# A change to a kernel

A Trainium2 kernel in Tile for eight cores. Each change is traced through the code before it is run; then its result is given, and at the end why.

## The inputs

From the reference program:

~~~python
kernel_name = 'mk_macaron_d1_jaxref_r8_68ff08'
_drawn_inputs = setup_float32
def setup_float32(seed: int=0):
    np.random.seed(seed)
    _w = jnp.asarray
    def _L0_attn_setup():
        import jax, jax.numpy as jnp
        import numpy as np
        D_MODEL = 128
        N_HEADS = 16
        D_K = D_MODEL // N_HEADS
        THETA = 10000.0
        def _rope(x, pos):
            half = D_K // 2
            inv_freq = THETA ** (-jnp.arange(0, half, dtype=jnp.float32) * 2.0 / D_K)
            ang = pos[:, None].astype(jnp.float32) * inv_freq[None, :]
            cos, sin = (jnp.cos(ang), jnp.sin(ang))
            x1, x2 = (x[..., 0::2], x[..., 1::2])
            r1 = x1 * cos - x2 * sin
            r2 = x1 * sin + x2 * cos
            out = jnp.stack([r1, r2], axis=-1).reshape(x.shape)
            return out
        key = jax.random.key(0)
        ks = jax.random.split(key, 5)
        b, s = (4, 256)
        sc = 1.0 / np.sqrt(D_MODEL)
        return {'x': jax.random.normal(ks[0], (b, s, D_MODEL), dtype=jnp.float32), 'Wq': jax.random.normal(ks[1], (D_MODEL, D_MODEL), dtype=jnp.float32) * sc, 'Wk': jax.random.normal(ks[2], (D_MODEL, D_MODEL), dtype=jnp.float32) * sc, 'Wv': jax.random.normal(ks[3], (D_MODEL, D_MODEL), dtype=jnp.float32) * sc, 'Wo': jax.random.normal(ks[4], (D_MODEL, D_MODEL), dtype=jnp.float32) * sc}
    _L0_attn_in = _L0_attn_setup()
    def _L0_ffn_setup():
        import jax, jax.numpy as jnp
        import numpy as np
        B, S, D, F, E = (4, 256, 128, 512, 8)
        LN_EPS = 1e-05
        key = jax.random.key(0)
        ks = jax.random.split(key, 6)
        sc = 0.02
        return {'x': jax.random.normal(ks[0], (B, S, D), dtype=jnp.float32), 'Wr': jax.random.normal(ks[1], (D, E), dtype=jnp.float32) * sc, 'br': jnp.zeros((E,), jnp.float32), 'ln_g': jnp.ones((D,), jnp.float32), 'ln_b': jnp.zeros((D,), jnp.float32), 'W1': jax.random.normal(ks[2], (E, D, F), dtype=jnp.float32) * sc, 'b1': jnp.zeros((E, F), jnp.float32), 'W2': jax.random.normal(ks[3], (E, F, D), dtype=jnp.float32) * sc, 'b2': jnp.zeros((E, D), jnp.float32)}
    _L0_ffn_in = _L0_ffn_setup()
    _d = {'L0_attn_x': _L0_attn_in['x'], 'L0_attn_Wq': _L0_attn_in['Wq'], 'L0_attn_Wk': _L0_attn_in['Wk'], 'L0_attn_Wv': _L0_attn_in['Wv'], 'L0_attn_Wo': _L0_attn_in['Wo'], 'L0_ffn_Wr': _L0_ffn_in['Wr'], 'L0_ffn_br': _L0_ffn_in['br'], 'L0_ffn_ln_g': _L0_ffn_in['ln_g'], 'L0_ffn_ln_b': _L0_ffn_in['ln_b'], 'L0_ffn_W1': _L0_ffn_in['W1'], 'L0_ffn_b1': _L0_ffn_in['b1'], 'L0_ffn_W2': _L0_ffn_in['W2'], 'L0_ffn_b2': _L0_ffn_in['b2']}
    _x0 = _d['L0_attn_x']
    _d['L0_attn_x'] = jax.random.normal(jax.random.fold_in(jax.random.key(0), 1), (4, 1024, 128), dtype=_x0.dtype)
    del _x0
    return _d
def setup_float32(seed=0):
    import zlib
    import numpy as np
    out = dict(_drawn_inputs(seed))
    spreads = {'L0_ffn_br': (0.0, 0.381),
     'L0_ffn_ln_g': (1.0, 0.6),
     'L0_ffn_ln_b': (0.0, 0.8),
     'L0_ffn_b1': (0.0, 0.8),
     'L0_ffn_b2': (0.0, 0.452)}
    factors = {'L0_ffn_Wr': 2.753, 'L0_ffn_W1': 4.869, 'L0_ffn_W2': 3.81}
    for name, (base, spread) in spreads.items():
        noise = np.random.default_rng([zlib.crc32(name.encode()), seed]).standard_normal(out[name].shape)
        drawn = base * np.exp(spread * noise) if base else spread * noise
        out[name] = jnp.asarray(drawn.astype(out[name].dtype))
    for name, factor in factors.items():
        out[name] = (out[name] * factor).astype(out[name].dtype)
    return out
def setup_inputs():
    return {k: jnp.asarray(v).astype(jnp.bfloat16) for k, v in setup_float32(0).items()}
~~~

## The kernel

This version passes the check below. Parts that the changes do not touch are left out, as marked.

~~~python
import numpy as np
import ml_dtypes
import concourse.bass as bass
import concourse.tile as tile
from concourse import mybir
from concourse.replica_groups import get_cc_xor_peer_info
BF = mybir.dt.bfloat16
F32 = mybir.dt.float32
I32 = mybir.dt.int32
A = mybir.AluOpType
F = mybir.ActivationFunctionType
X = mybir.AxisListType.X
# ... lines 13 to 17 left out
SCALE = 1.0 / float(np.sqrt(8.0))
SAFE = 75.0
def input_shard_spec():
    return {"L0_attn_x": (("core_a", "core_b"), None, None)}
def _tables():
# ... lines 23 to 26 left out
    cf = np.concatenate([ident, ident - 1.0 / 128.0, desc, hblk], axis=1)
    m16 = np.repeat(hblk[:, :, None], 64, axis=2).reshape(128, 1024)
    cb = np.concatenate([ident, m16, hblk @ hblk.T], axis=1).astype(ml_dtypes.bfloat16)
# ... lines 30 to 44 left out
    return cf, cb, sel, core.astype(ml_dtypes.bfloat16)
# ... lines 46 to 52 left out
    live = []
# ... lines 54 to 86 left out
def kernel(tc, ins, outs):
    nc = tc.nc
    out = outs[0]
    x_in = ins["L0_attn_x"]
# ... lines 91 to 95 left out
    PS = bass.MemoryType.PSUM
    with (
        tc.tile_pool(name="const", bufs=1) as cp,
        tc.tile_pool(name="work", bufs=2) as wp,
        tc.tile_pool(name="pp", bufs=12) as ppool,
        tc.tile_pool(name="psS", bufs=2, space=PS) as psS,
        tc.tile_pool(name="psO", bufs=1, space=PS) as psO,
        tc.tile_pool(name="psM", bufs=3, space=PS) as psM,
    ):
# ... lines 105 to 114 left out
        nc.scalar.dma_start(out=wr_b[:], in_=ins["L0_ffn_Wr"][:, :])
        cf = cp.tile([128, 280], F32, name="cf")
        nc.scalar.dma_start(out=cf[:], in_=cf_d[:, :])
        warm2 = cp.tile([128, 1], F32, name="warm2")
        nc.scalar.activation(warm2[:], warm[:], F.Exp)
# ... lines 120 to 122 left out
        nc.gpsimd.dma_start(out=gb_b[:, 0:1], in_=ins["L0_ffn_ln_g"][:].rearrange("(p o) -> p o", o=1))
        nc.gpsimd.dma_start(out=gb_b[:, 1:2], in_=ins["L0_ffn_ln_b"][:].rearrange("(p o) -> p o", o=1))
        br_b = cp.tile([128, 8], BF, name="br_b")
        nc.gpsimd.dma_start(out=br_b[:], in_=ins["L0_ffn_br"][:].partition_broadcast(128))
        nc.gpsimd.dma_start(out=sel[0:8, :], in_=sel_d[:, :])
        b1r = cp.tile([128, 512], BF, name="b1r")
        nc.gpsimd.memset(b1r[:], 0.0)
        b2r = cp.tile([8, 128], BF, name="b2r")
        dum = cp.tile([128, 512], BF, name="dum")
# ... lines 132 to 146 stand in the diff
            )
        ct = cp.tile([128, 1088], BF, name="ct")
        nc.sync.dma_start(out=ct[:], in_=core_d[bass.ds(cpar, 1), :, :].rearrange("o p f -> (o p) f"))
        nc.sync.dma_start(out=cb[:, 128:1280], in_=cb_d[:, 128:1280])
        identf = cf[:, 0:128]
        cmat = cf[:, 128:256]
        desc8 = cf[:, 256:264]
        hblk = cf[:, 264:280]
        identb = cb[:, 0:128]
# ... lines 156 to 162 left out
        one4 = cp.tile([128, 1], F32, name="one4")
        nc.vector.memset(one4[:], 1.0)
        powd = cp.tile([128, 1], F32, name="powd")
        nc.gpsimd.tensor_tensor(out=powd[:], in0=one4[:], in1=nhalf[:, 0:1], op=A.pow)
        ln2 = cp.tile([128, 1], F32, name="ln2")
        nc.vector.memset(ln2[:], float(np.log(2.0)))
        QK = [cp.tile([128, 2, 3, 64], BF, name=f"QK{t}") for t in range(4)]
        V = [cp.tile([128, 2, 16, 9], BF, name=f"V{t}") for t in range(4)]
        G = [cp.tile([128, 8, 128], BF, name=f"G{t}") for t in range(4)]
        x1 = [cp.tile([128, 128], F32, name=f"x1_{t}") for t in range(4)]
# ... lines 173 to 177 left out
        nc.scalar.copy(wr[:], wr_b[:])
        gb = cp.tile([128, 2], F32, name="gb")
        nc.scalar.copy(gb[:], gb_b[:])
        br = cp.tile([128, 8], F32, name="br")
        nc.scalar.copy(br[:], br_b[:])
        def dummy(n):
            dp = psO.tile([128, 512], F32, name="dp", tag="o")
            for _ in range(n):
                nc.tensor.matmul(dp[:], lhsT=dum[:, 0:128], rhs=dum[:], start=True, stop=True)
            return 512 * n
        def bankM():
            return psM.tile([128, 512], F32, name="bm", tag="m")
        def router(lps, sc, nt):
            small = lambda nm: wp.tile([128, nt, 8], F32, name=nm, tag=f"{nm}{nt}")
            bc = lambda ap: ap.unsqueeze(2).to_broadcast([128, nt, 8])
# ... lines 193 to 202 left out
            ohg = small("ohg")
            if nt == 1:
                nc.vector.scalar_tensor_tensor(out=L2[:, 0, :], in0=lps[:, 0, :], scalar=sc, in1=br[:], op0=A.mult, op1=A.add)
                nc.vector.reduce_max(out=mx[:], in_=L2[:], axis=X)
                nc.vector.scalar_tensor_tensor(out=val[:, 0, :], in0=L2[:, 0, :], scalar=mx[:], in1=desc8, op0=A.is_equal, op1=A.mult)
                nc.vector.reduce_max(out=m2[:], in_=val[:], axis=X)
                nc.vector.tensor_scalar(out=oh[:, 0, :], in0=val[:, 0, :], scalar1=m2[:], scalar2=None, op0=A.is_equal)
            else:
                L = small("L")
                nc.vector.tensor_tensor(out=L[:], in0=lps, in1=bc(sc), op=A.mult)
                nc.vector.tensor_tensor(out=L2[:], in0=L[:], in1=br[:].unsqueeze(1).to_broadcast([128, nt, 8]), op=A.add)
                nc.vector.reduce_max(out=mx[:], in_=L2[:], axis=X)
                eq = small("eq")
                nc.vector.tensor_tensor(out=eq[:], in0=L2[:], in1=bc(mx[:]), op=A.is_equal)
                nc.vector.tensor_tensor(out=val[:], in0=eq[:], in1=desc8.unsqueeze(1).to_broadcast([128, nt, 8]), op=A.mult)
                nc.vector.reduce_max(out=m2[:], in_=val[:], axis=X)
                nc.vector.tensor_tensor(out=oh[:], in0=val[:], in1=bc(m2[:]), op=A.is_equal)
            def gate():
                nc.gpsimd.tensor_tensor(out=ex[:], in0=L2[:], in1=bc(mx[:]), op=A.subtract)
                nc.scalar.activation(ex2[:], ex[:], F.Exp, bias=ln2[:])
                nc.vector.reduce_sum(out=ssum[:], in_=ex2[:], axis=X)
                nc.vector.reciprocal(out=rs[:], in_=ssum[:])
                nc.vector.tensor_tensor(out=ohg[:], in0=oh[:], in1=bc(rs[:]), op=A.mult)
                nc.gpsimd.tensor_tensor(out=ghb[:], in0=oh[:], in1=bc(rs[:]), op=A.mult)
                return ohg
            def gate_t(gT):
                gp = psM.tile([8, 512], BF, name="gtp", tag="m")
                for i in range(nt):
                    nc.tensor.transpose(gp[:, i * 128 : i * 128 + 128], ghb[:, i, :], identb)
                nc.vector.tensor_copy(out=gT, in_=gp[:, 0 : nt * 128])
# ... lines 233 to 238 stand in the diff
            N = nt * 128
            per = 512 // N
            if hpool is psS:
                hb = psS.tile([128, 4, N], F32, name="hps", tag="S")
                hv = [hb[:, c, :] for c in range(4)]
            else:
                bks = [bankM() for _ in range(4 // per)]
                hv = [bks[c // per][:, (c % per) * N : (c % per) * N + N] for c in range(4)]
            u = N * 0.0005
            yield (0.0, 4 * u)
            for c in range(4):
                nc.tensor.matmul(hv[c], lhsT=b1r[:, c::4], rhs=ohT, start=(c % per == 0), stop=False, skip_group_check=True)
            for e in range(8):
                if pre is not None:
                    yield from pre(e)
                if e == 6 and gate_t is not None:
                    yield (0.0, 0.1 * nt)
                    gate_t()
                t = yield (0.0, 4 * u)
                for c in range(4):
                    nc.tensor.matmul(hv[c], lhsT=w1[e // 2][:, e % 2, c::4], rhs=xm_of(e), start=False, stop=(e == 7), skip_group_check=True)
            hs = wp.tile([128, 4, N], BF, name="hs", tag=f"hs{nt}")
            for k in range(4 // per):
                src = hv[k * per].rearrange("p n -> p n") if per == 1 else None
                if hpool is psS:
# ... lines 264 to 266 left out
                if act and k % 2 == 0:
                    nc.scalar.activation(hs[:, k * per : k * per + per, :], src, F.Relu)
                else:
                    nc.vector.tensor_scalar(out=hs[:, k * per : k * per + per, :], in0=src, scalar1=0.0, scalar2=None, op0=A.max)
            rdy = t + 4 * u + (1.0 if act or nt == 1 else 1.6)
            for i in range(nt):
                sl = slice(i * 128, i * 128 + 128)
                ysel = wp.tile([128, 8, 128], BF, name="ysel")
                for hf in range(2):
# ... lines 276 to 288 stand in the diff
            yb = bankM()[:, 0:128]
            nc.tensor.matmul(yb, lhsT=gTi, rhs=b2r[:], start=True, stop=False)
            for e in range(8):
# ... lines 292 to 297 stand in the diff
        nc.gpsimd.memset(ohT2[:], 0.0)
        gT1 = cp.tile([8, 512], BF, name="gT1")
        def front():
            dummy(9)
            wps = bankM()
            nc.tensor.matmul(wps[:, 0:8], lhsT=cmat, rhs=wr[:], start=True, stop=True)
            wrc = cp.tile([128, 2, 8], BF, name="wrc")
            nc.scalar.copy(wrc[:, 0, :], wps[:, 0:8])
            xtp = psS.tile([128, 4, 128], BF, name="xtp", tag="S")
            for i in range(4):
                nc.tensor.transpose(xtp[:, i, :], xall[:, i, :], identb)
            xT = cp.tile([128, 512], BF, name="xT")
            nc.scalar.copy(xT[:], xtp[:].rearrange("p a b -> p (a b)"))
            mv = wp.tile([128, 4, 2], F32, name="mv4")
            ab = wp.tile([128, 2, 4], F32, name="ab4")
            rr = wp.tile([128, 2, 4], F32, name="rr4")
            sts = wp.tile([128, 4, 6], F32, name="st4")
            for i in range(4):
                nc.vector.bn_stats(out=sts[:, i, :], in_=xall[:, i, :])
            for i in range(4):
                nc.vector.bn_aggr(out=mv[:, i, :], in_=sts[:, i, :])
            nc.vector.tensor_scalar(out=ab[:, 0, :], in0=mv[:, :, 1], scalar1=EPS, scalar2=None, op0=A.add)
            nc.gpsimd.tensor_tensor(out=rr[:, 0, :], in0=ab[:, 0, :], in1=nhalf[:, 0:4], op=A.pow)
# ... lines 321 to 327 stand in the diff
                    nc.tensor.matmul(lps[:, i, :], lhsT=xT[:, i * 128 : i * 128 + 128], rhs=wrc[:, k, :], start=(k == 0), stop=(k == 1))
            dummy(10)
            oh, gate, gate_t = router(lps, rr[:, 0, :], 4)
            nb = wp.tile([128, 4], F32, name="nb4")
            nc.gpsimd.tensor_tensor(out=nb[:], in0=mv[:, :, 0], in1=rr[:, 1, :], op=A.mult)
            nbn = wp.tile([128, 4], F32, name="nbn4")
            nc.gpsimd.tensor_scalar(out=nbn[:], in0=nb[:], scalar1=-1.0, scalar2=None, op0=A.mult)
            zc = cp.tile([128, 4, 128], BF, name="zc")
            for i in range(2):
                nc.scalar.activation(zc[:, i, :], xall[:, i, :], F.Identity, bias=nbn[:, i : i + 1], scale=rr[:, 1, i : i + 1])
            for i in range(2, 4):
# ... lines 339 to 344 stand in the diff
            nc.vector.tensor_copy(out=ohT1[0:8, :], in_=otp[:].rearrange("p a b -> p (a b)"))
            xnT = cp.tile([128, 512], BF, name="xnT4")
            ztp = psS.tile([128, 4, 128], BF, name="ztp", tag="S")
            for i in range(4):
                nc.tensor.transpose(ztp[:, i, :], zc[:, i, :], identb)
            for i in range(2):
                nc.scalar.activation(xnT[:, 256 * i : 256 * i + 256], ztp[:, 2 * i : 2 * i + 2, :].rearrange("p a b -> p (a b)"), F.Identity, bias=gb[:, 1:2], scale=gb[:, 0:1])
            dummy(6)
            mk = cp.tile([128, 4, 512], BF, name="mk4")
            def masks(e):
                if e == 0:
                    for k in range(3):
                        yield from mask1(k)
                elif e + 2 < 8:
                    yield from mask1(e + 2)
            def mask1(e):
                yield (0.0, 0.3)
                mp = bankM()
                nc.tensor.matmul(mp[:], lhsT=sel[:, e * 128 : e * 128 + 128], rhs=ohT1[:], start=True, stop=True)
                if e % 2 == 0:
                    nc.vector.tensor_tensor(out=xm1[:, e, :], in0=mp[:], in1=xnT[:], op=A.mult)
                else:
# ... lines 367 to 400 stand in the diff
            nc.vector.bn_aggr(out=mv[:], in_=st[:])
            ab = wp.tile([128, 1], F32, name="ab2")
            nc.vector.tensor_scalar(out=ab[:], in0=mv[:, 1:2], scalar1=EPS, scalar2=None, op0=A.add)
            rr = wp.tile([128, 1], F32, name="rr2")
            nc.gpsimd.tensor_tensor(out=rr[:], in0=ab[:], in1=nhalf[:, 0:1], op=A.pow)
            xa = wp.tile([128, 128], BF, name="xa")
            nc.vector.tensor_scalar(out=xa[:], in0=x1[t][:], scalar1=mv[:, 0:1], scalar2=rr[:, 0:1], op0=A.subtract, op1=A.mult)
            now = yield (now + 2.0, 0.1)
            xps = psM.tile([128, 128], BF, name="xps", tag="m")
            nc.tensor.transpose(xps[:], xa[:], identb)
            xaT = wp.tile([128, 128], BF, name="xaT")
            nc.scalar.copy(xaT[:], xps[:])
            now = yield (now + 0.6, 0.45)
            qk = psM.tile([128, 4, 128], F32, name="qk", tag="m")
            for i in range(4):
                nc.tensor.matmul(qk[:, i, :], lhsT=wT[:, i, :], rhs=xaT[:], start=True, stop=True)
            vp = psM.tile([64, 2, 128], F32, name="vp", tag="m")
            for hb in range(2):
                nc.tensor.matmul(vp[:, hb, :], lhsT=xaT[:, 64 * hb : 64 * hb + 64], rhs=wT[:, 4, :], start=True, stop=True)
            sq = wp.tile([128, 128], BF, name="sq")
            nc.scalar.activation(sq[:], qk[:, 0, :], F.Square)
            sqs[t] = sq
            ev["sq", t] = now + 0.45 + 0.5
            t1 = wp.tile([128, 2, 128], F32, name="t1")
            t2 = wp.tile([128, 2, 128], F32, name="t2")
            cos = ct[:, t * 128 : t * 128 + 128].unsqueeze(1).to_broadcast([128, 2, 128])
            sin = ct[:, 512 + t * 128 : 640 + t * 128].unsqueeze(1).to_broadcast([128, 2, 128])
            nc.vector.tensor_tensor(out=t1[:], in0=qk[:, 0:2, :], in1=cos, op=A.mult)
            nc.vector.tensor_tensor(out=t2[:], in0=qk[:, 2:4, :], in1=sin, op=A.mult)
            nc.vector.tensor_tensor(out=QK[t][:, :, 0:2, :].rearrange("p h a j -> p a h j"), in0=t1[:].rearrange("p a (h j) -> p a h j", h=2),
                in1=t2[:].rearrange("p a (h j) -> p a h j", h=2), op=A.add)
            nc.scalar.copy(V[t][0:64, :, :, 0:8], vp[:].rearrange("p s (h d) -> p s h d", d=8))
            for arm in tc.SwitchCoreId([POOL], n=128):
                pi = _peer(arm, (arm.logical % 8) ^ 1)
                kw = dict(remote_sem=cc.sems[t], pid=pi.peer_pid, routing_id=pi.peer_routing_id, dma_engine_mask=pi.peer_dma_mask)
                for hb in range(2):
                    cc.remote_dma(QK[t][:, hb, 2, :], QK[t][:, hb, 1, :], **kw)
                cc.remote_dma(V[t][64:128], V[t][0:64], **kw)
            ev["own", t] = now + 0.45 + 1.0
            ev["kv", t] = now + 0.45 + 1.2 + 2.5
        hblkb = cp.tile([128, 16], BF, name="hblkb")
# ... lines 442 to 448 stand in the diff
            nc.vector.tensor_scalar(out=gc[:], in0=gp, scalar1=1.0e3, scalar2=-1.0e3, op0=A.min, op1=A.max)
            gs = cp.tile([128, 128], BF, name="gs")
            nc.gpsimd.tensor_tensor(out=gs[:], in0=gc[:], in1=bmask, op=A.mult)
            now = yield (now + 1.2, 0.1)
            g2 = bankM()[:, 0:128]
            nc.tensor.matmul(g2, lhsT=gs[:], rhs=gs[:], start=True, stop=True)
            g2s = cp.tile([128, 128], BF, name="g2s")
            nc.vector.tensor_copy(out=g2s[:], in_=g2)
            now = yield (now + 0.8, 0.1)
            g4 = bankM()[:, 0:128]
# ... lines 459 to 462 left out
            nc.gpsimd.tensor_tensor(out=g8[:], in0=g4s[:], in1=g4s[:], op=A.mult)
            rsum = cp.tile([128, 1], F32, name="rsum")
            nc.vector.reduce_sum(out=rsum[:], in_=g8[:], axis=X)
            now = yield (now + 2.5, 0.1)
            hp = bankM()
            nc.tensor.matmul(hp[0:16, 0:1], lhsT=hblk, rhs=rsum[:], start=True, stop=True)
            tr8 = cp.tile([16, 1], F32, name="tr8")
            nc.vector.tensor_copy(out=tr8[:], in_=hp[0:16, 0:1])
            root = cp.tile([16, 1], F32, name="root")
# ... lines 472 to 478 stand in the diff
        mxs = cp.tile([16, 4], F32, name="mxs")
        def guard(half):
            for t in (2 * half, 2 * half + 1):
                now = yield (at_ev(("sq", t)), 0.07)
                nps = bankM()[0:16, 0:128]
                nc.tensor.matmul(nps, lhsT=hblkb[:], rhs=sqs[t][:], start=True, stop=True)
                nc.vector.reduce_max(out=mxs[:, t : t + 1], in_=nps, axis=X)
# ... lines 486 to 505 stand in the diff
        def build_bq(s, eng):
            t, hb = s // 2, s % 2
            bq = bqh[s // 4][:, s % 4]
            eng.tensor_tensor(
                out=bq, in0=QK[t][:, hb, 0, :].unsqueeze(1).to_broadcast([128, 16, 64]), in1=m16, op=A.mult
            )
            return bq
        def op_view(ob, hb):
            return ob[:, 144 * hb : 144 * hb + 144].rearrange("p (j v) -> p j v", v=18)
        def normalise(ob, sfx=""):
            at = wp.tile([128, 2, 8, 8], BF, name="at", tag="at" + sfx)
            rz = wp.tile([128, 2, 8], F32, name="rz", tag="rz" + sfx)
            ov = ob[:, 0:288].rearrange("p (s j v) -> p s j v", s=2, v=18)
            for par in range(2):
                ps_ = slice(64 * par, 64 * par + 64)
                nc.vector.reciprocal(out=rz[ps_, :, :], in_=ov[ps_, :, :, 9 * par + 8])
                nc.vector.tensor_tensor(
                    out=at[ps_, :, :, :], in0=ov[ps_, :, :, 9 * par : 9 * par + 8], in1=rz[ps_, :, :].unsqueeze(3).to_broadcast([64, 2, 8, 8]), op=A.mult
                )
            return at
        def proj_t(ob, at, sfx=""):
            aps = ob[0:64, 288:416].bitcast(BF).rearrange("p (s q) -> p s q", s=2)
            for hb in range(2):
                nc.tensor.transpose(aps[:, hb, :], at[:, hb].rearrange("p j d -> p (j d)"), identb)
# ... lines 530 to 532 left out
        def proj_o(ob, aT, w):
            wps = ob[:, 0:128]
            for hb in range(2):
                hs_ = slice(64 * hb, 64 * hb + 64)
                for par in range(2):
                    nc.tensor.matmul(wps[hs_, :], lhsT=aT[:, hb, 64 * par : 64 * par + 64], rhs=w[:, par, :], start=(par == 0), stop=(par == 1), skip_group_check=True)
            return wps
        def true_max(half):
            n = 4 * half + 4
            mb = cp.tile([128, n + 3, 2, 64], BF, name=f"mb{half}")
            nc.vector.memset(mb[:, 0 : n - 1], 0.0)
            nc.vector.memset(mb[:, n : n + 3], NEG)
            nc.vector.tensor_copy(out=mb[:, n - 1], in_=cmask.unsqueeze(1).to_broadcast([128, 2, 64]))
# ... lines 546 to 551 stand in the diff
                mo = i // 8 * 128
                sp = psS.tile([128, 1024], F32, name="slp", tag="S")
                for kt in range(n):
                    blk = sp[:, kt * 128 : kt * 128 + 128]
                    nc.tensor.matmul(blk, lhsT=mbf[:, bass.ds((kt + 3) * 128 - mo, 128)], rhs=identb, start=True, stop=False, skip_group_check=True)
                    nc.tensor.matmul(
                        blk, lhsT=bqf[:, bass.ds(i * 128, 128)], rhs=QK[kt // 2][:, kt % 2, 1:3, :],
                        start=False, stop=True, skip_group_check=True,
                    )
                mx = wp.tile([128, 1], F32, name="smx")
                nc.vector.reduce_max(out=mx[:], in_=sp[:, 0 : n * 128], axis=X)
                nm = wp.tile([128, 1], F32, name="snm")
                nc.vector.tensor_scalar(out=nm[:], in0=mx[:], scalar1=-SCALE, scalar2=None, op0=A.mult)
                pe = wp.tile([128, 1024], BF, name="spe", bufs=1)
                nc.scalar.activation(pe[:, 0 : n * 128], sp[:, 0 : n * 128], F.Exp, scale=SCALE, bias=nm[:])
                acc = sp[:, 512:530]
                for kt in range(n):
                    tp = sp[:, 64 * kt : 64 * kt + 64].bitcast(BF)
                    nc.tensor.transpose(tp, pe[:, kt * 128 : kt * 128 + 128], identb)
                    pT = wp.tile([128, 128], BF, name="spT")
                    nc.vector.tensor_copy(out=pT[:], in_=tp)
                    nc.tensor.matmul(
                        acc, lhsT=pT[:], rhs=V[kt // 2][:, kt % 2, bass.ds(j2, 2), :], start=(kt == 0), stop=(kt == n - 1), skip_group_check=True,
                    )
                nc.vector.tensor_copy(out=osf[:, bass.ds(i * 18, 18)], in_=acc)
            for i, t in enumerate((2 * half, 2 * half + 1)):
                ob = psS.tile([128, 512], F32, name="obt", tag="S")
                at = normalise(osb[:, 2 * i : 2 * i + 2].rearrange("p s j v -> p (s j v)"), "s")
# ... lines 580 to 585 stand in the diff
            units = [(s, kt) for s in range(4 * half, 4 * half + 4) for kt in range(s + 1)]
            pts = {}
            eend = {}
# ... lines 589 to 595 stand in the diff
                    return INF
                r = bqt[units[ns][0]]
                return max(r, eend[ns - 2] + 0.05) if ns >= 2 else r
            def rp():
                if npv >= ns:
                    return INF
                s, kt = units[npv]
                r = eend[npv] + 0.1
                if kt == 0 and s % 2 == 0 and s > 0:
                    r = max(r, ev.get(("ob", s // 2 - 1), INF))
                return r
            while npv < n:
                nxt_s = rs() <= rp()
                dg = ns < n and units[ns][0] == units[ns][1]
                now = yield ((lambda: min(rs(), rp())), (0.95 if dg else 0.47) if nxt_s else 0.24, (2048 if dg else 1024) if nxt_s else 144)
                if rs() <= now:
                    s, kt = units[ns]
                    tk, hk = kt // 2, kt % 2
                    sp = psS.tile([128, 2, 512], F32, name="sp", tag="S")
                    for g in range(2):
                        if kt == s:
                            nc.tensor.matmul(
                                sp[:, g, :], lhsT=identb, rhs=cmask.unsqueeze(1).to_broadcast([128, 8, 64]), start=True, stop=False, skip_group_check=True
                            )
                    for g in range(2):
                        nc.tensor.matmul(
                            sp[:, g, :], lhsT=QK[tk][:, hk, 1:3, :].rearrange("p a j -> p (a j)"), rhs=bqs[s][:, 8 * g : 8 * g + 8, :],
# ... lines 623 to 625 left out
                    nc.scalar.activation(pt[:], sp[:].rearrange("p g f -> p (g f)"), F.Exp, scale=SCALE)
                    pts[ns] = pt
                    act = max(act, now + 0.3 + 0.25) + 1.06
                    eend[ns] = act
                    ns += 1
                else:
# ... lines 632 to 643 left out
                    if s % 2 == 1 and kt == s:
                        ev["pv", t] = now + 0.4
        def fin_att(t):
            now = yield (at_ev(("pv", t)), 0.0)
            ob = ob_of[t]
            at = normalise(ob)
            now = yield (now + 1.0, 0.15)
            aT = proj_t(ob, at)
            now = yield (now + 0.55, 0.2)
            wps = proj_o(ob, aT, woT[t // 2])
            nc.vector.tensor_tensor(out=x2[t][:], in0=wps, in1=x1[t][:], op=A.add)
            ev["ob", t] = now + 0.6
            ev["x2", t] = now + 0.6
        def moe2(tiles):
            nt = len(tiles)
            N = 128 * nt
            last = 3 in tiles
            now = yield (at_ev(*[("x2", t) for t in tiles]), 0.0)
            mv = wp.tile([128, nt, 2], F32, name="mv", tag=f"mv{nt}")
            for i, tt in enumerate(tiles):
# ... lines 664 to 667 left out
            nc.vector.tensor_scalar(out=ab[:, 0, :], in0=mv[:, :, 1], scalar1=1.0 + EPS, scalar2=EPS * EPS, op0=A.mult, op1=A.add)
            nc.vector.tensor_scalar(out=ab[:, 1, :], in0=mv[:, :, 1], scalar1=EPS, scalar2=None, op0=A.add)
            rr = wp.tile([128, 2, nt], F32, name="rr", tag=f"rr{nt}")
            nc.gpsimd.tensor_tensor(out=rr[:], in0=ab[:], in1=nhalf[:, 0 : 2 * nt].rearrange("p (a b) -> p a b", a=2), op=A.pow)
            z = wp.tile([128, nt, 128], F32, name="z", tag=f"z{nt}")
            for i, tt in enumerate(tiles):
                nc.vector.tensor_scalar(
                    out=z[:, i, :], in0=x2[tt][:], scalar1=mv[:, i, 0:1], scalar2=rr[:, 0, i : i + 1], op0=A.subtract, op1=A.mult
                )
            sA = wp.tile([128, nt], F32, name="sA", tag=f"sA{nt}")
# ... lines 678 to 684 stand in the diff
            zT = wp.tile([128, N], F32, name="zT", tag=f"zT{nt}")
# ... lines 686 to 701 stand in the diff
            xm = wp.tile([128, 8, N], BF, name="xm", tag=f"xm{nt}", bufs=1 if nt > 1 else 2)
            ne = 512 // N
            rdy = [now + 0.7]
            xmr = {}
            def masks(e):
                if e % ne == 0:
                    n0 = e if e == 0 else e + ne
                    for e0 in ([0, ne] if e == 0 else [e + ne]):
                        if e0 >= 8:
                            continue
                        t = yield (rdy[0], 0.3)
# ... lines 713 to 718 stand in the diff
                        xmr[e0] = t + 1.2
                    yield (xmr[e], 0.0)
            def finish(i, yb, te):
# ... lines 722 to 728 stand in the diff
                if me == 0:
                    tot = 0
                    for r in range(1, 8):
                        a = get_cc_xor_peer_info(arm.logical + r, r, node_id_4=arm.node_id_4)
                        tot += bin(a.peer_dma_mask).count("1")
                    cc.wait_inc(cc.sems[4 + t], tot, acquire=[G[t][:, 1:8, :]])
                else:
                    pi = _peer(arm, 0)
# ... lines 737 to 742 left out
        shared = [QK[t][:, hb, 2, :] for t in range(4) for hb in range(2)] + [V[t][64:128] for t in range(4)] + [G[t][:, 1:8, :] for t in range(4)]
        with tc.collective(replica_groups=[list(range(8))], shared_outs=shared, sems=8) as cc:
            def fin1(half):
                def f(i, yb, te):
                    t = 2 * half + i
                    nc.vector.tensor_tensor(out=x1[t][:], in0=yb, in1=xall[:, t, :], op=A.add)
                    ev["x1", t] = te + 0.4
                return f
            with tc.manual_schedule(engines={ET.PE, ET.DVE, ET.Activation}):
                gate1, masks1, gt1 = front()
            with tc.manual_schedule(engines={ET.PE, ET.Activation}):
                ohg1 = gate1()
                A_, B_ = slice(0, 256), slice(256, 512)
                def m1b():
                    yield (0.0, 0.0)
                    yield from layers(2, ohT1[:, B_], gT1[:, B_], lambda e: xm1[:, e, B_], lambda i: ohg1[:, 2 + i, :], fin1(1), psS, True)
                def guards():
                    yield from guard(0)
# ... lines 761 to 769 stand in the diff
                    if not ob_of or ("x2", 3) in ev:
                        n = min(int(gap * 0.6 / 0.26), -(-int(short) // 512))
                        return dummy(n) if n > 0 else 0
                    if ("x2", max(ob_of)) in ev:
                        return 0
                    ob = ob_of[max(ob_of)]
                    n = min(int(gap * 0.6 / 0.05), -(-int(short) // 96))
                    for _ in range(n):
# ... lines 778 to 786 stand in the diff
~~~

## The check

Each version is built for the chip and then run in the instruction-level simulator with its race detector on. The run must end, and the outputs must be finite and agree with the reference within bounds. A version can fail by a data race, a semaphore race, a deadlock, NaN or inf, wrong values, a read of memory that it has not written, or a refusal by the build. The simulator fills memory that was never written with NaN and refuses most reads of bytes that still belong to an earlier tile. Tile gives a tile its slot at its first write; tiles of one tag take their slots in the order in which the code first writes them, while other ready work may be reordered; a deadlock over slots is found when the kernel is built.

## Change 1, to the kernel above

~~~diff
--- before.py
+++ after.py
@@ -132,15 +132,15 @@
         nc.vector.memset(dum[:], 0.0)
         nc.gpsimd.dma_start(out=b1r[0:8, :], in_=ins["L0_ffn_b1"][:, :])
         nc.gpsimd.dma_start(out=b2r[:], in_=ins["L0_ffn_b2"][:, :])
+        wqkvo = cp.tile([128, 4, 128], BF, name="wqkvo")
+        for i, nm in enumerate(("Wq", "Wk", "Wv", "Wo")):
+            nc.sync.dma_start(out=wqkvo[:, i, :], in_=ins["L0_attn_" + nm][:, :])
         w1 = []
         for q in range(4):
             a = cp.tile([128, 2, 512], BF, name=f"w1_{q}")
             nc.sync.dma_start(out=a[:], in_=ins["L0_ffn_W1"][2 * q : 2 * q + 2, :, :].rearrange("e d f -> d e f"))
             w1.append(a)
         w2t = [cp.tile([128, 4, 4, 128], BF, name=f"w2_{q}") for q in range(2)]
-        wqkvo = cp.tile([128, 4, 128], BF, name="wqkvo")
-        for i, nm in enumerate(("Wq", "Wk", "Wv", "Wo")):
-            nc.sync.dma_start(out=wqkvo[:, i, :], in_=ins["L0_attn_" + nm][:, :])
         for q in range(2):
             nc.sync.dma_start(
                 out=w2t[q][:], in_=ins["L0_ffn_W2"][4 * q : 4 * q + 4, :, :].rearrange("e (p c) d -> p e c d", c=4)
@@ -233,6 +233,8 @@
             return oh, gate, gate_t
         ev = {}
         spawned = []
+        def tail():
+            return ("pv", 3) in ev
         def at_ev(*names):
             return lambda: max(ev.get(n, INF) for n in names)
         def layers(nt, ohT, gT, xm_of, ohg_of, finish, hpool, act, pre=None, gate_t=None):
@@ -276,13 +278,19 @@
                     yp = None
                     for c in range(4):
                         t = yield (rdy, 0.26)
+                        if c == 0 and hf == 0:
+                            wide = psS.tile([128, 2, 512], F32, name="yps", tag="S") if hpool is psS or ("pv", 3) in ev else None
                         if c == 0:
-                            yp = bankM()
-                        nc.tensor.matmul(yp[:], lhsT=hs[:, c, sl], rhs=w2t[hf][:, :, c, :], start=(c == 0), stop=(c == 3))
-                    nc.vector.tensor_tensor(
-                        out=ysel[:, 4 * hf : 4 * hf + 4, :], in0=yp[:].rearrange("p (e d) -> p e d", e=4),
-                        in1=ohg_of(i)[:, 4 * hf : 4 * hf + 4].unsqueeze(2).to_broadcast([128, 4, 128]), op=A.mult,
-                    )
+                            yp = bankM()[:] if wide is None else wide[:, hf, :]
+                        nc.tensor.matmul(yp, lhsT=hs[:, c, sl], rhs=w2t[hf][:, :, c, :], start=(c == 0), stop=(c == 3))
+                    if hf == 1 and tail():
+                        for e in range(4, 8):
+                            nc.scalar.activation(ysel[:, e, :], yp[:, (e - 4) * 128 : (e - 3) * 128], F.Copy, scale=ohg_of(i)[:, e : e + 1])
+                    else:
+                        nc.vector.tensor_tensor(
+                            out=ysel[:, 4 * hf : 4 * hf + 4, :], in0=yp.rearrange("p (e d) -> p e d", e=4),
+                            in1=ohg_of(i)[:, 4 * hf : 4 * hf + 4].unsqueeze(2).to_broadcast([128, 4, 128]), op=A.mult,
+                        )
                 spawned.append(combine(i, ysel, gT[:, sl], finish, t + 1.25))
         def combine(i, ysel, gTi, finish, rdy):
             t = yield (rdy, 0.6)
@@ -292,6 +300,29 @@
                 nc.tensor.matmul(yb, lhsT=identb, rhs=ysel[:, e, :], start=False, stop=(e == 7))
             finish(i, yb, t + 0.6)
         xm1 = cp.tile([128, 8, 512], BF, name="xm1")
+        wT = cp.tile([128, 5, 128], BF, name="wT")
+        woT = [cp.tile([64, 2, 128], BF, name=f"woT{h}") for h in range(2)]
+        wop = cp.tile([128, 2, 64], BF, name="wop")
+        def prep_w():
+            pw = psS.tile([128, 4, 128], BF, name="pw", tag="S")
+            for i in range(3):
+                nc.tensor.transpose(pw[:, i, :], wqkvo[:, i, :], identb)
+            for i, dst in ((0, 0), (1, 1), (2, 4)):
+                nc.scalar.copy(wT[:, dst, :], pw[:, i, :])
+            for i in range(2):
+                sv = pw[:, i, :].rearrange("p (i two) -> p i two", two=2)
+                dv = wT[:, 2 + i, :].rearrange("p (i two) -> p i two", two=2)
+                nc.scalar.mul(dv[:, :, 0], sv[:, :, 1], -1.0)
+                nc.scalar.copy(dv[:, :, 1], sv[:, :, 0])
+            wov = wqkvo[:, 3, :].rearrange("p (j two d) -> p two j d", two=2, d=8)
+            for par in range(2):
+                nc.gpsimd.tensor_copy(out=wop[:, par, :].rearrange("p (j d) -> p j d", d=8), in_=wov[:, par])
+        def prep_wo():
+            pw2 = psM.tile([64, 2, 128], BF, name="pw2", tag="m")
+            for par in range(2):
+                nc.tensor.transpose(pw2[:, par, :], wop[:, par, :], identb)
+            nc.scalar.copy(woT[0][:], pw2[:])
+            nc.scalar.copy(woT[1][:], pw2[:])
         ohT1 = cp.tile([128, 512], BF, name="ohT1")
         nc.vector.memset(ohT1[:], 0.0)
         ohT2 = cp.tile([128, 2, 256], BF, name="ohT2")
@@ -321,7 +352,7 @@
             nc.vector.tensor_scalar(out=ab[:, 1, :], in0=mv[:, :, 1], scalar1=1.0 + EPS, scalar2=EPS * EPS, op0=A.mult, op1=A.add)
             nc.gpsimd.tensor_tensor(out=rr[:, 1, :], in0=ab[:, 1, :], in1=nhalf[:, 0:4], op=A.pow)
             nc.vector.tensor_tensor(out=wrc[:, 1, :], in0=wps[:, 0:8], in1=wrc[:, 0, :], op=A.subtract)
-            dummy(3)
+            prep_w()
             lps = bankM()[:, 0:32].rearrange("p (i e) -> p i e", e=8)
             for i in range(4):
                 for k in range(2):
@@ -339,6 +370,7 @@
                 nc.vector.tensor_scalar(
                     out=zc[:, i, :], in0=xall[:, i, :], scalar1=mv[:, i, 0:1], scalar2=rr[:, 1, i : i + 1], op0=A.subtract, op1=A.mult
                 )
+            prep_wo()
             otp = psM.tile([8, 4, 128], BF, name="otp", tag="m")
             for i in range(4):
                 nc.tensor.transpose(otp[:, i, :], oh[:, i, :], identb)
@@ -367,34 +399,9 @@
                     nc.scalar.copy(mk[:, e // 2, :], mp[:])
                     nc.vector.tensor_tensor(out=xm1[:, e, :], in0=mk[:, e // 2, :], in1=xnT[:], op=A.mult)
             return gate, masks, lambda: gate_t(gT1[:])
-        wT = cp.tile([128, 5, 128], BF, name="wT")
-        woT = [cp.tile([64, 2, 128], BF, name=f"woT{h}") for h in range(2)]
-        def prep_w():
-            t = yield (1.0, 0.4)
-            pw = psM.tile([128, 4, 128], BF, name="pw", tag="m")
-            for i in range(3):
-                nc.tensor.transpose(pw[:, i, :], wqkvo[:, i, :], identb)
-            for i, dst in ((0, 0), (1, 1), (2, 4)):
-                nc.scalar.copy(wT[:, dst, :], pw[:, i, :])
-            for i in range(2):
-                sv = pw[:, i, :].rearrange("p (i two) -> p i two", two=2)
-                dv = wT[:, 2 + i, :].rearrange("p (i two) -> p i two", two=2)
-                nc.scalar.mul(dv[:, :, 0], sv[:, :, 1], -1.0)
-                nc.scalar.copy(dv[:, :, 1], sv[:, :, 0])
-            wop = cp.tile([128, 2, 64], BF, name="wop")
-            wov = wqkvo[:, 3, :].rearrange("p (j two d) -> p two j d", two=2, d=8)
-            for par in range(2):
-                nc.scalar.copy(wop[:, par, :].rearrange("p (j d) -> p j d", d=8), wov[:, par])
-            t = yield (t + 1.8, 0.2)
-            pw2 = psM.tile([64, 2, 128], BF, name="pw2", tag="m")
-            for par in range(2):
-                nc.tensor.transpose(pw2[:, par, :], wop[:, par, :], identb)
-            nc.scalar.copy(woT[0][:], pw2[:])
-            nc.scalar.copy(woT[1][:], pw2[:])
-            ev["w"] = t + 1.0
         sqs = {}
         def qkv(t):
-            now = yield (at_ev(("x1", t), "w"), 0.0)
+            now = yield (at_ev(("x1", t)), 0.0)
             st = wp.tile([128, 6], F32, name="st")
             nc.vector.bn_stats(out=st[:], in_=x1[t][:])
             mv = wp.tile([128, 2], F32, name="mvq")
@@ -442,7 +449,7 @@
         nc.scalar.copy(hblkb[:], hblk)
         kq = cp.tile([16, 1], F32, name="kq")
         def key_bound():
-            now = yield (at_ev("w"), 0.1)
+            now = yield (0.3, 0.1)
             gp = bankM()[:, 0:128]
             nc.tensor.matmul(gp, lhsT=wT[:, 1, :], rhs=wT[:, 1, :], start=True, stop=True)
             gc = cp.tile([128, 128], F32, name="gc")
@@ -472,7 +479,11 @@
             nc.gpsimd.tensor_tensor(out=root[:], in0=tr8[:], in1=eighth[0:16, :], op=A.pow)
             big = cp.tile([16, 1], F32, name="big")
             nc.gpsimd.tensor_scalar(out=big[:], in0=root[:], scalar1=500.0, scalar2=1.0e25, op0=A.is_ge, op1=A.mult)
-            nc.gpsimd.tensor_tensor(out=kq[:], in0=root[:], in1=big[:], op=A.add)
+            rb = cp.tile([16, 1], F32, name="rb")
+            nc.gpsimd.tensor_tensor(out=rb[:], in0=root[:], in1=big[:], op=A.add)
+            ri = cp.tile([16, 1], F32, name="ri")
+            nc.vector.reciprocal(out=ri[:], in_=rb[:])
+            nc.vector.tensor_scalar(out=kq[:], in0=ri[:], scalar1=(SAFE / SCALE) ** 2 / 128.0, scalar2=None, op0=A.mult)
             ev["kq"] = now + 1.5
         bqs = {}
         bqh = [cp.tile([128, 4, 16, 64], BF, name=f"bqh{h}") for h in range(2)]
@@ -486,20 +497,17 @@
             now = yield (at_ev("kq"), 0.0)
             pr = wp.tile([16, 1], F32, name="pr")
             nc.vector.scalar_tensor_tensor(
-                out=pr[:], in0=mxs[:, 2 * half + 1 : 2 * half + 2], scalar=mxs[:, 2 * half : 2 * half + 1], in1=kq[:], op0=A.max, op1=A.mult
+                out=pr[:], in0=mxs[:, 2 * half + 1 : 2 * half + 2], scalar=mxs[:, 2 * half : 2 * half + 1], in1=kq[:], op0=A.max, op1=A.is_gt
             )
             now = yield (now + 0.8, 0.05)
             bp = bankM()
-            nc.tensor.matmul(bp[0:1, 0:16], lhsT=pr[:], rhs=cf[0:16, 0:16], start=True, stop=True)
-            bm_ = wp.tile([1, 1], F32, name="bmx")
-            nc.vector.reduce_max(out=bm_[:], in_=bp[0:1, 0:16], axis=X)
+            nc.tensor.matmul(bp[0:1, 0:1], lhsT=pr[:], rhs=one4[0:16, :], start=True, stop=True)
             fl = wp.tile([1, 1], I32, name="fl")
-            nc.vector.tensor_scalar(out=fl[:], in0=bm_[:], scalar1=(SAFE / SCALE) ** 2 / 128.0, scalar2=None, op0=A.is_gt)
+            nc.vector.tensor_scalar(out=fl[:], in0=bp[0:1, 0:1], scalar1=1.0, scalar2=None, op0=A.min)
             for t in (2 * half, 2 * half + 1):
                 cc.wait_inc(cc.sems[t], 48, acquire=[QK[t][:, 0, 2, :], QK[t][:, 1, 2, :], V[t][64:128]])
             yield (max(now + 0.6, ev["kv", 2 * half + 1]), 0.8)
-            for k in range(4):
-                bqs[4 * half + k] = build_bq(4 * half + k, nc.vector)
+            bqs[4 * half] = build_bq(4 * half, nc.vector)
             v = nc.values_load(fl[0:1, 0:1], min_val=0, max_val=1)
             with tc.If(v > 0):
                 true_max(half)
@@ -546,6 +554,8 @@
             mbf = mb[:].rearrange("p n a q -> p (n a q)")
             osb = cp.tile([128, 4, 8, 18], F32, name=f"osb{half}")
             bqf = bqh[half][:].rearrange("p k h q -> p (k h q)")
+            for k in range(1, 4):
+                build_bq(4 * half + k, nc.vector)
             osf = osb[:].rearrange("p k j v -> p (k j v)")
             with tc.For_i(0, 32) as i:
                 j2 = (i % 8) * 2
@@ -580,6 +590,8 @@
                 wps = proj_o(ob, proj_t(ob, at, "s"), woT[half])
                 nc.vector.tensor_tensor(out=x1[t][:], in0=wps, in1=x1[t][:], op=A.add)
             nc.vector.memset(bqf, 0.0)
+            for t in (2 * half, 2 * half + 1):
+                nc.vector.memset(QK[t][:, :, 0, :], 0.0)
             nc.vector.memset(woT[half][:], 0.0)
         ob_of = {}
         def attention(half):
@@ -589,7 +601,9 @@
             ns = npv = 0
             act = 0.0
             now = yield (at_ev(("guard", half)), 0.0)
-            bqt = {s: now + 0.5 * (k > 0) + 1.2 * k for k, s in enumerate(range(4 * half, 4 * half + 4))}
+            for k in range(1, 4):
+                bqs[4 * half + k] = build_bq(4 * half + k, nc.vector if k == 1 else nc.gpsimd)
+            bqt = {4 * half + k: now + (0.0, 1.0, 2.6, 4.9)[k] for k in range(4)}
             n = len(units)
             def rs():
                 if ns >= n or ns >= npv + 10:
@@ -678,7 +692,7 @@
             nc.gpsimd.tensor_tensor(out=sA[:], in0=rr[:, 1, :], in1=ab[:, 0, :], op=A.mult)
             sB = wp.tile([128, nt], F32, name="sB", tag=f"sB{nt}")
             nc.gpsimd.tensor_tensor(out=sB[:], in0=sA[:], in1=rr[:, 0, :], op=A.mult)
-            now = yield (now + 1.0 + 0.9 * nt, 0.27 * nt)
+            now = yield (now + 2.2 + 0.6 * nt, 0.27 * nt)
             zps = bankM()
             for i in range(nt):
                 nc.tensor.transpose(zps[:, i * 128 : i * 128 + 128], z[:, i, :], identf)
@@ -686,16 +700,16 @@
             nc.vector.tensor_copy(out=zT[:], in_=zps[:, 0:N])
             xnT = wp.tile([128, N], BF, name="xnT", tag=f"xnT{nt}")
             nc.vector.tensor_scalar(out=xnT[:], in0=zps[:, 0:N], scalar1=gb[:, 0:1], scalar2=gb[:, 1:2], op0=A.mult, op1=A.add)
-            now = yield (now + 0.3 * nt + 0.7, 0.1 * nt)
+            now = yield (now + 0.4 * nt + 0.8, 0.1 * nt)
             lps = bankM()[:, 0 : 8 * nt].rearrange("p (i e) -> p i e", e=8)
             for i in range(nt):
                 nc.tensor.matmul(lps[:, i, :], lhsT=zT[:, i * 128 : i * 128 + 128], rhs=wr[:], start=True, stop=True)
             oh, gate, gate_t = router(lps, sB[:] if nt > 1 else sB[:, 0:1], nt)
-            now = yield (now + 1.5, 0.1 * nt)
+            now = yield (now + 1.5 + 0.5 * nt, 0.1 * nt)
             otp = psM.tile([8, 512], BF, name="otp", tag="m")
             for i in range(nt):
                 nc.tensor.transpose(otp[:, i * 128 : i * 128 + 128], oh[:, i, :], identb)
-            ohT = ohT2[:, tiles[0] // 2, 0:N]
+            ohT = ohT2[:, tiles[0] // 2, 128 * (tiles[0] % 2) : 128 * (tiles[0] % 2) + N]
             nc.vector.tensor_copy(out=ohT[0:8, :], in_=otp[:, 0:N])
             gT = wp.tile([8, N], BF, name="gT", tag=f"gT{nt}")
             ohg = gate()
@@ -713,6 +727,10 @@
                         mp = bankM()[:].rearrange("p (e n) -> p e n", e=ne)
                         for k in range(ne):
                             nc.tensor.matmul(mp[:, k, :], lhsT=sel[:, (e0 + k) * 128 : (e0 + k) * 128 + 128], rhs=ohT, start=True, stop=True)
+                        if tail() and e0 // ne % 2 == 1:
+                            mk = wp.tile([128, ne, N], BF, name="mkt")
+                            nc.scalar.copy(mk[:], mp)
+                            mp = mk[:]
                         nc.vector.tensor_tensor(
                             out=xm[:, e0 : e0 + ne, :], in0=mp, in1=xnT[:].unsqueeze(1).to_broadcast([128, ne, N]), op=A.mult
                         )
@@ -722,7 +740,7 @@
                 t = tiles[i]
                 nc.vector.tensor_tensor(out=G[t][:, 0, :], in0=yb, in1=x2[t][:], op=A.add)
                 gather(t)
-            yield from layers(nt, ohT, gT[:], lambda e: xm[:, e, :], lambda i: ohg[:, i, :], finish, psS if last else psM, last, masks, lambda: gate_t(gT[:]))
+            yield from layers(nt, ohT, gT[:], lambda e: xm[:, e, :], lambda i: ohg[:, i, :], finish, psM, last, masks, lambda: gate_t(gT[:]))
         def gather(t):
             for arm in tc.SwitchCoreId([POOL], n=128):
                 me = arm.logical % 8
@@ -761,9 +779,6 @@
                     ev["guard", 0] = 0.0
                     yield from guard(1)
                     ev["guard", 1] = 0.0
-                def moe2s():
-                    yield from moe2([0, 1])
-                    yield from moe2([2, 3])
                 def fill(gap, short):
                     if short <= 0:
                         return 0
@@ -778,9 +793,9 @@
                         nc.tensor.matmul(ob[:, 416:512], lhsT=dum[:, 0:128], rhs=dum[:, 0:96], start=False, stop=False, skip_group_check=True)
                     return 96 * n
                 _merge([
-                    attention(0), attention(1), fin_att(0), fin_att(1), fin_att(2), fin_att(3), guards(),
+                    moe2([3]), attention(0), attention(1), fin_att(0), fin_att(1), fin_att(2), fin_att(3), guards(),
                     qkv(0), qkv(1), qkv(2), qkv(3),
                     key_bound(),
                     layers(2, ohT1[:, A_], gT1[:, A_], lambda e: xm1[:, e, A_], lambda i: ohg1[:, i, :], fin1(0), psS, True, masks1, gt1),
-                    prep_w(), m1b(), moe2s(),
+                    m1b(), moe2([0, 1]), moe2([2]),
                 ], fill, spawned)
~~~

### Trace

1. The hunks, in order.
 - `wqkvo` is loaded before `w1` on the sync queue.
 - `tail()` is new.
 - `layers` puts `yp` in `wide`, a psS tile of tag "S", and may evacuate half 1 on ScalarE.
 - `wT`, `woT` and `wop` move ahead of `front`. `prep_w` (tag "S") and `prep_wo` (tag "m") become plain calls inside `front`, and event "w" goes.
 - `key_bound` stores C divided by the bound, and `guard` compares and counts.
 - `guard` builds one `bq`, `true_max` builds three and also zeroes Q, and `attention` builds three, two of them on GpSimd.
 - `moe2` timing changes, the `ohT2` column changes, `mkt` is new, hidden banks always come from psM, and the merge list gets `moe2([3])`, `moe2([0, 1])` and `moe2([2])`.

2. DMA move and weight preparation. Who writes `wT` before `key_bound` and `qkv` read it, now that "w" is gone? `front()` runs in full before `_merge`, and it calls `prep_w()` and `prep_wo()`. The `nc.scalar.copy(wT[:, dst, :], ...)` calls write 0, 1 and 4, and the mul/copy pair writes 2 and 3. All five slices are written earlier in program order, and Tile adds the waits. `at_ev(("x1", t))` passes one name that is a tuple, which unpacks correctly.

3. `wop` is now copied by `nc.gpsimd.tensor_copy` from `wqkvo` to `wop`. Both are SBUF, so the rule that GpSimd cannot touch PSUM does not apply. PE waits for this copy in `prep_wo`. Does the copy wait on later PE work? Its only input is a DMA, and the Pool work printed around it reads DVE results such as `ab`, so no cycle appears.

4. PSUM slots in `front`. Tag "S" takes `xtp`, `pw`, then `ztp`. `ztp` needs a slot of `xtp` or `pw`, whose transposes and copies are all issued earlier. Tag "m" takes `wps`, `lps`, `pw2`, then `otp`. The fourth needs one of three released: `wps` is last read by the `wrc[:, 1, :]` subtract, ahead of `lps`. Closed.

5. `wide` is [128, 2, 512] F32, which is 4096 bytes or two banks, the size of `sp`. The pools hold 2x2 + 1 + 3 = 8 banks, unchanged. `yp` is an AP in both arms, `wide[:, hf, :]` being one bank. For hf=0, c=0 the tile is chosen; for hf=1, c=0 the same `wide` is used; c=3 stops each group. DVE reading bank 0 while PE writes bank 1 is no collision. Each group has `start` on its own bank only.

6. Can tag "S" lock up in the first MoE? Worst order: hpsA, hpsB, then wideA1. A's ReLU reads precede its `wide`, so wideA1 takes hpsA's slot. wideA2 can take wideA1's slot after its two DVE reads, even while hpsB is still filling. With wideA1 and wideB1 both half filled, would a third writer queue ahead of their matmuls? `attention(0)` waits for guard 0, hence for both `x1` of A, hence for the end of A's `wide` tiles. Then B holds one slot at most, and `sp` cycles through the other. No third holder is found.

7. Can the tail lock up? `wide` appears in `moe2` only once ("pv", 3) exists, when no `sp` remains to be issued. `moe2([2])` and `moe2([3])` hold one each, two slots. `moe2([0, 1])` would be a third; it becomes ready when x2 of tiles 0 and 1 exist, long before, with 26 attention units of about 1.06 us following. Unlikely.

8. psM with three slots. Tile [0, 1] has per = 2, so two hidden banks; tiles [2] and [3] have per = 4, one bank each. Two plus one would leave none for the `masks` bank. `moe2([0, 1])` needs about 3.4 + 1.6 + 2.5 us before `layers`, then roughly 5 us of matmuls. Tile 2's x2 follows 11 units of attention (about 12 us), and its own chain adds about 2.8 + 1.2 + 2.0 us. The overlap seems missed by a margin, though `_merge` is left out. Tiles 2 and 3 together hold two, leaving one. This is the main residual risk.

9. nt = 1 operands. `hv[c]` is columns 128c to 128c+127 of one bank; `start` is set only for c=0, and the PSUM page of the Trainium skill says the cleared bits make c=1..3 overwrite. `ohT2` for tile 3 is [1, 128:256] and for tile 2 [1, 0:128], disjoint, rows 8 up zeroed by the memset. In the router's nt == 1 arm, `sB[:, 0:1]`, `mx[:]` and `m2[:]` serve as per-partition scalars. The tile lines of `mx` and `m2` are left out. `xm`, `hs`, `z` get tags ending in 1, with bufs 2 for two users.

10. `mkt` is [128, ne, N], always 512 elements. For nt=1, ne=4: e0=0 goes direct; e0=4, if `tail()` holds, is copied by ScalarE, then multiplied. Shapes agree. The `F.Copy` activation scales by `ohg_of(i)[:, e : e + 1]`, a [128,1] F32 SBUF operand, which the ScalarE page of the Trainium skill allows as scale; slices for e=4..7 are columns 0 to 511 of `yp`. Every `ysel` row is written.

11. Guard arithmetic. Before: max times kq, greatest over 16, greater than C. Now kq = C / (root + big), and `is_gt` gives 0 or 1 per head; the ones-matmul counts them, min 1 makes the flag. With root at least 500, kq falls to about 1e-24 scale and the flag is raised. `pr` [16,1] and `one4[0:16, :]` [16,1] give [1,1]. `one4` is memset to 1. Equivalent up to rounding at the threshold.

12. `bq` builds. In the usual path `guard` builds s=4h, and `attention` builds 4h+1..4h+3 after ("guard", half). In the fallback `true_max` builds the three itself before the loop reads `bqf`; afterwards `bqf` is zeroed and Q is zeroed, so the later builds of `attention` yield zeros as the memset formerly did. Does zeroing `QK[t][:, :, 0, :]` disturb a send? The remote DMA reads index 1 and lands in index 2. GpSimd reads `QK` and `m16`, both SBUF.

13. New SBUF is `mkt` (2 KiB) plus nt=1 copies of small tiles, of the order of 10 KiB; the printed tiles leave large room.

14. Forecast: no certain fault is found. The riskiest new access is the psM hidden bank of `moe2([2])` against the two of `moe2([0, 1])`; the x2 wait `at_ev(*[("x2", t) for t in tiles])` keeps them apart by several modelled microseconds. A pass is expected, with a slot deadlock as the leading alternative.

Verdict before the run: it passes the check (chance of passing: 72 in 100).

### Result

The version deadlocked.

~~~text
concourse.bass_interp.DeadlockException: Deadlock detected!
Tile slp_1463 (needed by I-1442, BassTileConditionalBlock from kernel.py::512) is waiting for a slot of tag 'S' of pool 'psS' (bufs=2); only 1 of that tag's slots is held (by yps_1410), but this control-flow block can't start until as many are free as its body uses.
If the tiles on a line above must be live at the same time, raise bufs= for their tag or give some of them another tag.
Core 0, ins I-1531, InstTensorTensor from kernel.py::517 deadlocked waiting for instruction I-1527, InstMemset from kernel.py::592 to complete in instruction I-1531
Core 0, ins I-1531, InstTensorTensor from kernel.py::517 deadlocked waiting for instruction I-1465, InstMatmult from kernel.py::567 to complete in instruction I-1531
Core 0, ins I-1531, InstTensorTensor from kernel.py::517 deadlocked waiting for instruction I-1528, InstMemset from kernel.py::594 to complete in instruction I-1531
Core 0, ins I-1531, InstTensorTensor from kernel.py::517 deadlocked waiting for instruction I-1469, InstMatmult from kernel.py::567 to complete in instruction I-1531
Core 0, ins I-1531, InstTensorTensor from kernel.py::517 deadlocked waiting for instruction I-1448, InstTensorTensor from kernel.py::517 to complete in instruction I-1531
Core 0, ins I-1532, InstTensorTensor from kernel.py::
~~~

## Trying a fix

The message says that the block at 512, `with tc.If(v > 0):` in `guard`, cannot start until tag 'S' has as many free slots as its body uses. `true_max` uses `slp` and `obt`, so likely both; `yps_1410` holds one. `hpool is psS` makes every first-MoE output a `wide` tile open across the yields of both halves. A's tiles precede guard 0, so this is B's: `_merge` issued the block between its matmuls. The rest stand behind the block, while the block waits for them. Step 6 counted `sp`, not the block. Lines 517, 567, 592 and 594 are dependents; the last message is cut. A repair can keep 'S' free there. Taking `bankM()` again in the first MoE does so without delaying the guard; the tail keeps `wide`, since both blocks precede ("pv", 3).

~~~diff
--- before.py
+++ after.py
@@ -280,5 +280,5 @@
                         t = yield (rdy, 0.26)
                         if c == 0 and hf == 0:
-                            wide = psS.tile([128, 2, 512], F32, name="yps", tag="S") if hpool is psS or ("pv", 3) in ev else None
+                            wide = psS.tile([128, 2, 512], F32, name="yps", tag="S") if tail() else None
                         if c == 0:
                             yp = bankM()[:] if wide is None else wide[:, hf, :]
~~~

The patch alters no yield, so the merge order should stay: at the first block no `yps` exists and the message named no other holder. Tag "m" carries one more half-open bank in the first MoE, as the passing version did. Remaining risks are two hidden banks of `moe2([0, 1])` meeting that of `moe2([2])`, three `wide` tiles in the tail, or a race or wrong value that the deadlock hid. A pass is likelier than not. Chance of passing: 77 in 100.

The patched version passed the check.

The run confirms that giving the first MoE's outputs `bankM()` cures the fault for the check; the patched version was not run on a chip. That the merge put the block between B's matmuls is inferred from the message and the printed events, since `_merge` is left out. Of the lines called dependents above, 567, 592 and 594 are in the block's own body; the printed instruction that waits for them, I-1531 from line 517, stands behind the block. It does not prove the tail's `wide` or the ScalarE evacuation, which no run tested alone. The patch gives up `wide` for A too, which data already orders before `guard(0)`. B's `hps` still uses tag "S" across yields, clear only by the merge's times: another place to mend.

## Why change 1 failed

A control-flow block starts only when as many slots of a tag are free as its body takes for tiles first written in it; the result states this for tag 'S'. On PE and Activation, `manual_schedule` keeps the written order, so matmuls merged behind such a block cannot run to release a tile that it needs. Before the change `yp` came from tag "m", which no printed line of the block's body takes.

On a chip. The build stops while the instructions are being ordered, so no program exists and nothing reaches a chip.

The trace in hindsight. Step 6 failed. It asked whether tag "S" could lock and closed with "B holds one slot at most, and `sp` cycles through the other." It assumed that one free slot is enough for whatever comes next. Step 12 visited `true_max` but checked only values and operands. The `yield` before each `wide` matmul, the `tc.If` in `guard`, and `manual_schedule` over PE were all printed, and together show the possible cycle.

Step 11 also errs: C is 45000/128, about 351.6, so `kq` falls to about 3.5e-23, not 1e-24.

Step 14 ranked the `psM` overlap of `moe2([0, 1])` and `moe2([2])` as riskiest. The patched version has the same hidden banks there and passes. Step 14 also credits the x2 wait with keeping them apart, but it sets only when each may start.

To carry over. When a tile's writes are spread over `yield`s of a merged, manually ordered schedule, check every control-flow block that the merge can place inside its lifetime: the block needs all the slots that its body takes for tiles first written in it free at once, including those of a branch that is rarely taken.
